# A change to a kernel

A Trainium2 kernel in raw Bass. Each change is traced through the code before it is run; then its result is given, and at the end why.

## The inputs

The reference program's inputs, by name, type and shape:

~~~text
x: float32 [4, 256, 512]
ctx_4096: float32 [4, 64, 512]
g_xattn: float32 [2]
g_ffn: float32 [2]
L0_xattn_Wq: float32 [512, 4096]
L0_xattn_bq: float32 [4096]
L0_xattn_Wkv: float32 [512, 2048]
L0_xattn_bkv: float32 [2048]
L0_xattn_Wo: float32 [4096, 512]
L0_xattn_bo: float32 [512]
L0_ffn_w_gate_up: float32 [2752, 512]
L0_ffn_w_down: float32 [512, 1376]
L1_xattn_Wq: float32 [512, 4096]
L1_xattn_Wk: float32 [512, 1024]
L1_xattn_Wv: float32 [512, 1024]
L1_xattn_Wo: float32 [4096, 512]
L1_xattn_q_norm_w: float32 [128]
L1_xattn_k_norm_w: float32 [128]
L1_ffn_base_W: float32 [512, 512]
L1_ffn_gate_W: float32 [28, 512]
L1_ffn_lora_A: float32 [28, 8, 512]
L1_ffn_lora_B: float32 [28, 512, 8]
~~~

## The kernel

This version passes the check below. Parts that the changes do not touch are left out, as marked.

~~~python
import math
import concourse.bass as bass
from concourse import mybir
from contextlib import ExitStack
F32 = mybir.dt.float32
F32R = mybir.dt.float32r
ALU = mybir.AluOpType
ACT = mybir.ActivationFunctionType
AX = mybir.AxisListType
PART = 128
BATCH, SEQ, HID = 4, 256, 512
CTX = 64
CH = HID // PART
NT = BATCH * SEQ // PART
HD = 128
NKV = 8
GH = 4
# ... lines 18 to 20 left out
NEXP, RANK = 28, 8
LR = NEXP * RANK
LN_EPS, RMS_EPS = 1e-5, 1e-6
# ... lines 24 to 27 left out
def f(ap):
    return ap.bitcast(F32)
def mm3(pe, out, w, m, start, stop):
    pe.matmul(out, w[1], m[0], start=start, stop=False)
    pe.matmul(out, w[0], m[1], start=False, stop=False)
    return pe.matmul(out, w[0], m[0], start=False, stop=stop)
# ... lines 34 to 44 left out
class LayerNorm:
# ... lines 46 to 54 left out
    def pool_rstd(self, pool, c, t):
# ... lines 56 to 58 left out
        pool.tensor_scalar(k.ln_nb[:, t:t + 1], k.ln_mv[:, t, 0:1], -1.0, None, ALU.mult).then_inc(self.ms, 1)
        pool.wait_ge(self.ms, 2 * m + 1)
        pool.tensor_tensor(k.ln_rs[:, t:t + 1], k.ln_rs[:, t:t + 1], k.minus_half[:, 0:1], ALU.pow).then_inc(self.ms, 1)
        pool.wait_ge(self.ms, 2 * m + 2)
        pool.tensor_tensor(k.ln_nb[:, t:t + 1], k.ln_nb[:, t:t + 1], k.ln_rs[:, t:t + 1], ALU.mult).then_inc(self.rstd, 1)
    def act_norm(self, act, c, t):
        k, m = self.k, NT * c + t
        act.wait_ge(self.rstd, m + 1)
        if m >= 2:
            act.wait_ge(self.turned, m - 1)
        n = HID - 1 if c == 0 else HID
        act.activation(k.xn_tok[:, t % 2, 0:n], k.x[:, t, 0:n], ACT.Identity, bias=k.ln_nb[:, t:t + 1],
                       scale=k.ln_rs[:, t:t + 1]).then_inc(self.xn, 1)
# ... lines 72 to 79 left out
    def act_hi(self, act, c, t, bank):
        k, m = self.k, NT * c + t
        act.wait_ge(self.turned, m + 1)
        act.activation(k.xnT[0][:, :, t * PART:(t + 1) * PART], bank.rearrange("p (c q) -> p c q", c=CH),
                       ACT.Copy).then_inc(self.hi_done, 1)
    def dve_lo(self, dve, c, t, bank):
        k, m = self.k, NT * c + t
        dve.wait_ge(self.hi_done, m + 1)
        dve.tensor_tensor(k.xnT[1][:, :, t * PART:(t + 1) * PART], bank.rearrange("p (c q) -> p c q", c=CH),
                          f(k.xnT[0][:, :, t * PART:(t + 1) * PART]), ALU.subtract).then_inc(self.split, 1)
def attn0_phase(nc, k, sem, ln):
    in_ctx, in_x, in_small = sem("in_ctx"), [sem(f"in_x{t}") for t in range(4)], sem("in_small")
    ident0, ident, gates, gbo_done, ctx_hi, ctx_lo, xn_one, bo_added = (
        sem(n) for n in ("ident0", "ident", "gates", "gbo", "ctx_hi", "ctx_lo", "xn_one", "bo_added"))
    kv_in, q_in, o_in, kv_hi, q_hi, o_hi, kv_lo, q_lo, o_lo, bias_in = (
        sem("a0_" + n) for n in ("kv_in", "q_in", "o_in", "kv_hi", "q_hi", "o_hi", "kv_lo", "q_lo", "o_lo", "bias_in"))
# ... lines 96 to 103 left out
    ORDER = sum(OWN_PREP.values(), []) + sum(NEXT_PREP.values(), [])
    FILLS, OWN = len(ORDER), sum(map(len, OWN_PREP.values()))
    HEAD = FILLS - OWN
    LN_TILES = 4
    HEAD_ORDER = [("kv", 0), ("kv", 1)] + [("wk", j) for j in range(8)] + [("vw", 0, 0)]
# ... lines 109 to 119 left out
    def place(base, fill):
        if base is None:
            at = slot = HEAD_ORDER.index(fill)
        else:
            at, slot = base + ORDER.index(fill), HEAD + ORDER.index(fill)
# ... lines 125 to 144 left out
    def sync(sp):
# ... lines 146 to 163 left out
        sp.wait_ge(q_lo, NKV * CONV["q"])
# ... lines 165 to 167 left out
    def gpsimd(pool):
# ... lines 169 to 171 left out
        def lo_piece(kind, g, i):
            s = piece(kind, i)
            pool.wait_ge(hi_of[kind], CONV[kind] * g + i + 1)
            pool.tensor_tensor(wts[kind][1][:, s], raw[kind][:, s], f(wts[kind][0][:, s]), ALU.subtract).then_inc(lo_of[kind], 1)
# ... lines 176 to 209 left out
        def body(g, nxt):
            for t in range(NT):
# ... lines 212 to 215 left out
                pool.tensor_tensor(p, p, spread(k.rinv0[:, t % 4, :]), ALU.mult).then_inc(p_ready, 1)
# ... lines 217 to 222 left out
                if isinstance(g, int) and g == 0:
                    pool.tensor_tensor(k.x[:, t, :], k.x[:, t, :], k.gbo[:, :], ALU.add).then_inc(bo_added, 1)
        pool.memset(k.ident[:, :], 0.0).then_inc(ident0, 1)
        pool.memset(k.minus_half[:, :], -0.5)
        pool.wait_ge(ident0, 1)
        pool.affine_select(out=k.ident[:, :], in_=k.ident[:, :], compare_op=ALU.not_equal, fill=1.0,
                           base=0, pattern=[[-1, PART]], channel_multiplier=1).then_inc(ident, 1)
        pool.wait_ge(ctx_hi, 1)
        pool.tensor_tensor(k.ctxT[1][:, :], k.xn_tok[:, :, :].rearrange("p a b -> p (a b)"), f(k.ctxT[0][:, :]),
                           ALU.subtract).then_inc(ctx_lo, 1)
# ... lines 233 to 244 left out
    def vector(dve):
        def head_kv():
# ... lines 247 to 250 left out
            dve.tensor_tensor(k.w_kv[1][:, :], k.raw_kv[:, 0:KVW], f(k.w_kv[0][:, :]), ALU.subtract).then_inc(kv_lo, CONV["kv"])
        def head_q():
# ... lines 253 to 261 left out
            dve.tensor_copy(k.w_q[0][:, :], k.raw_q[:, :]).then_inc(q_hi, CONV["q"])
            dve.wait_ge(q_hi, CONV["q"])
            dve.tensor_tensor(k.w_q[1][:, :], k.raw_q[:, :], f(k.w_q[0][:, :]), ALU.subtract).then_inc(q_lo, CONV["q"])
# ... lines 265 to 267 left out
        def prep(base, fill):
            (at, bank), kind = place(base, fill), fill[0]
            dve.wait_ge(prep_hi, at + 1)
# ... lines 271 to 288 left out
        def x_add(g, t):
# ... lines 290 to 292 left out
            dve.scalar_tensor_tensor(out=k.x[:, t, :], in0=o_bank[t % 2], scalar=k.gate[:, 0:1],
                                     in1=k.x[:, t, :], op0=ALU.mult, op1=ALU.add).then_inc(x_done, 1)
        def body(g, nxt):
            base = HEAD + FILLS * g
            for s in range(NT + 3):
# ... lines 298 to 316 left out
                if 2 <= s < NT + 2:
                    t = s - 2
                    dve.wait_ge(pt_hi, n - 1)
                    dve.tensor_tensor(k.pT0[1][:, t % 2, :], pt_bank[:, 0:256], f(k.pT0[0][:, t % 2, :]),
                                      ALU.subtract).then_inc(pt_lo, 1)
# ... lines 322 to 353 left out
    def scalar(act):
        def prep(base, fill):
            (at, bank), kind = place(base, fill), fill[0]
            act.wait_ge(prep_full, at + 1)
# ... lines 358 to 376 left out
        def body(g, nxt):
            base = HEAD + FILLS * g
            for s in range(NT + 3):
# ... lines 380 to 384 left out
                if 2 <= s < NT + 2:
                    act.wait_ge(pt_full, n - 1)
                    act.activation(k.pT0[0][:, s % 2, :], pt_bank[:, 0:256], ACT.Copy).then_inc(pt_hi, 1)
# ... lines 388 to 403 left out
        act.activation(k.gbo[:, :], k.bo[:, :], ACT.Copy, scale=k.gate[:, 0:1]).then_inc(gbo_done, 1)
# ... lines 405 to 420 left out
    def tensor(pe):
        def prep(base, fill, g):
            (at, bank), kind = place(base, fill), fill[0]
            if not (isinstance(at, int) and at < 3):
                pe.wait_ge(prep_free, at - 2)
# ... lines 426 to 432 left out
            elif kind == "wk":
                c, hp = divmod(fill[1], 2)
                if fill[1] == 0:
                    pe.wait_ge(prep_free, place(base, ("kv", 0))[0] + 1)
                    pe.wait_ge(q_lo, CONV["q"] * (g + 1))
# ... lines 438 to 497 left out
        pe.wait_ge(ident, 1)
# ... lines 499 to 514 left out
def ffn0_loads(k, sem):
# ... lines 516 to 543 left out
    def w_lo(eng, n):
        raw, hi, lo = chunk(n)
        eng.wait_ge(k.gu_whi, n + 1)
        eng.tensor_tensor(lo, raw, f(hi), ALU.subtract).then_inc(k.gu_wlo, 1)
    k.gu_whi = sem("f0_gu_whi")
    k.ffn0_gate_up, k.ffn0_down, k.ffn0_slices, k.ffn0_w_hi, k.ffn0_w_lo = gate_up, down, slices, w_hi, w_lo
def ffn0_phase(nc, k, sem, ln):
# ... lines 551 to 561 left out
    def ln_tiles(n):
        if 0 <= n < 3:
            return 1, 5 + n, o_bank[n]
        if IC + 1 <= n < IC + 5:
            return 2, n - IC - 1, o_bank[n - IC - 1]
        return None
    with nc.Block() as block:
# ... lines 569 to 581 left out
        def _(pool):
            def dn(i):
# ... lines 584 to 586 left out
                pool.tensor_tensor(k.w_dn[1][p, i, :], raw[p, (i - i0) * HID:(i - i0 + 1) * HID],
                                   f(k.w_dn[0][p, i, :]), ALU.subtract).then_inc(dn_lo, 1)
            for n, (half, i) in enumerate(STEPS):
# ... lines 590 to 597 left out
                pool.tensor_tensor(k.hT[1][p, i, :], k.f_h[p, n % 2, :], f(k.hT[0][p, i, :]), ALU.subtract).then_inc(h_lo, 1)
# ... lines 599 to 603 left out
        def _(dve):
# ... lines 605 to 613 left out
            for n, (half, i) in enumerate(STEPS):
# ... lines 615 to 621 left out
                dve.scalar_tensor_tensor(out=k.f_a[p, s, :], in0=k.f_tanh[p, s, :], scalar=1.0, in1=gate_bank[s][p, :],
                                         op0=ALU.add, op1=ALU.mult).then_inc(a_done, 1)
# ... lines 624 to 626 left out
                dve.scalar_tensor_tensor(out=k.f_h[p, s, :], in0=k.f_a[p, s, :], scalar=0.5, in1=up_bank[s][p, :],
                                         op0=ALU.mult, op1=ALU.mult).then_inc(h_done, 1)
# ... lines 629 to 632 left out
                if i == IC - 1:
                    for j in range(4):
                        dve.wait_ge(o_full, 4 * half + j + 1)
                        t = 4 * half + j
                        dve.scalar_tensor_tensor(out=k.x[:, t, :], in0=o_bank[j][:, :], scalar=k.gate[:, 2:3],
                                                 in1=k.x[:, t, :], op0=ALU.mult, op1=ALU.add).then_inc(x_done, 1)
# ... lines 639 to 646 left out
        def _(act):
            def hi(n):
# ... lines 649 to 651 left out
                act.activation(k.hT[0][p, i, :], k.f_h[p, n % 2, :], ACT.Copy).then_inc(h_hi, 1)
# ... lines 653 to 696 left out
def attn1_loads(k, sem):
# ... lines 698 to 701 left out
    def split_kv(dve):
        dve.wait_ge(k.a1_in["kv"], 16)
        dve.tensor_copy(k.w_kv[0][:, :], raw["kv"]).then_inc(k.a1_kv_whi, 2)
        dve.wait_ge(k.a1_kv_whi, 2)
        dve.tensor_tensor(k.w_kv[1][:, :], raw["kv"], f(k.w_kv[0][:, :]), ALU.subtract).then_inc(k.a1_kv_wlo, 2)
    k.a1_kv_whi, k.a1_kv_wlo = sem("a1_kv_whi"), sem("a1_kv_wlo")
# ... lines 708 to 721 stand in the diff
    def sems(*names):
        return [sem("a1_" + n) for n in names]
# ... lines 724 to 742 stand in the diff
            "q": [w[:, :, :].rearrange("p a b -> p (a b)") for w in k.w_q],
            "o": [w[:, :, :].rearrange("p a b -> p (a b)") for w in k.w_o]}
    cols = {"kv": CH * 2 * HD, "q": CH * GH * HD, "o": GH * HID}
    raw = {"kv": k.raw_kv, "q": k.raw_q, "o": k.raw_o}
    arrived = k.a1_in
    whi, wlo = {"kv": kv_whi, "q": q_whi, "o": o_whi}, {"kv": kv_wlo, "q": q_wlo, "o": o_wlo}
    def y_start(b):
        return (0, 8, 15, 23)[b]
    def y_bank(b, kind, j=0):
        order = ["kv"] + (["cx"] if b % 2 == 0 else []) + ["q0", "q1", "pv0", "pv1", "d0", "d1"]
# ... lines 753 to 766 stand in the diff
        return ap.rearrange("p (b k) -> p b k", b=2)
# ... lines 768 to 775 stand in the diff
    def weights(kind, g, i):
        s = piece(kind, i)
        if kind == "kv" and isinstance(g, int) and g == NKV:
            c = slice(2 * i, 2 * i + 2)
            return k.raw_ag[:, c, :], k.w_ag[0][:, c, 0:LR + NEXP], k.w_ag[1][:, c, 0:LR + NEXP]
# ... lines 781 to 787 left out
    ffn1 = Ffn1(k, sem, ln, free={"kv": kv_wlo, "q": q_wlo, "exp": exp_done, "scores": s_full, "w_kv": kv_full,
                                  "turned": t_split, "x": x_added, "whi": kv_whi}, conv=CONV, units=UNITS)
    with nc.Block() as block:
# ... lines 791 to 801 left out
        def _(pool):
            def p_scale(n, j):
# ... lines 804 to 806 left out
                pool.tensor_tensor(p, p, k.rinv[:, stat(j)].unsqueeze(2).to_broadcast([PART, 2, KEYS]),
                                   ALU.mult).then_inc(p_scaled_pool, 1)
            def body(g, first, nxt):
                for b in range(BATCH):
                    n = BATCH * g + b
                    pool.wait_ge(ssk_ready, n + 1)
                    pool.tensor_tensor(k.rk[:, :], k.ssk[:, :], k.rms_eps[:, 0:3], ALU.add).then_inc(rk_ms, 1)
                    pool.wait_ge(rk_ms, n + 1)
                    pool.tensor_tensor(k.rk[:, :], k.rk[:, :], k.minus_half[:, 0:3], ALU.pow).then_inc(rk_ready, 1)
# ... lines 816 to 826 stand in the diff
                for t in range(4, NT):
                    ln.pool_rstd(pool, 3, t)
            loop(pool, body, tail)
        @block.vector
        def _(dve):
            def w_lo(kind, g, i):
                src, hi, lo = weights(kind, g, i)
                dve.wait_ge(whi[kind], CONV[kind] * g + i + 1)
                dve.tensor_tensor(lo, src, f(hi), ALU.subtract).then_inc(wlo[kind], 1)
            def t_lo(n, b, j):
                hp, kt = divmod(j, 3)
                bank = x_bank(b, "t", j)
                dve.wait_ge(t_hi, 6 * (n - 1) + j + 1)
# ... lines 840 to 842 left out
                else:
                    for i in range(2):
                        last = dve.tensor_tensor(k.pT[0][halves[1 - i], 2, 2 * hp + i, :], bank[halves[i], 0:SEQ],
                                                 f(k.pT[0][halves[i], 2, 2 * hp + i, :]), ALU.subtract)
                last.then_inc(t_split, 1)
            def pv_lo(n, b, hp):
                dve.wait_ge(pv_hi, 2 * (n - 1) + hp + 1)
                dve.tensor_tensor(k.oT[1][:, 2 * hp:2 * hp + 2, :],
                                  y_bank(b, "pv", hp)[:, :].rearrange("p (h q) -> p h q", h=2),
                                  f(k.oT[0][:, 2 * hp:2 * hp + 2, :]), ALU.subtract).then_inc(pv_split, 1)
            def x_add(n, b, j):
                t = 2 * ((b - 1) % BATCH) + j
# ... lines 855 to 868 stand in the diff
                if j == 0:
                    dve.wait_ge(rq_ready, n + 1)
                dve.wait_ge(mx_ready, 4 * n + j + 1)
                dve.scalar_tensor_tensor(out=k.nb[:, stat(j)], in0=k.mx[:, stat(j)], scalar=-1.0, in1=k.rq[:, stat(j)],
                                         op0=ALU.mult, op1=ALU.mult).then_inc(nb_ready, 1)
            def scale_p(n, j):
                tile, hp = PAIRS[j]
                dve.wait_ge(exp_done, 4 * n + j + 1)
                dve.reciprocal(k.rinv[:, stat(j)], k.rs[:, stat(j)]).then_inc(rinv_ready, 1)
# ... lines 878 to 886 stand in the diff
                    n, prev = BATCH * g + b, not (first and b == 0)
                    dve.wait_ge(kv_hi, n + 1)
                    bank = y_bank(b, "kv")[:, :].rearrange("p (t n) -> p t n", t=2)
                    dve.tensor_tensor(k.v[1][:, b, 0:2, :], bank[:, :, HD:2 * HD], f(k.v[0][:, b, 0:2, :]),
                                      ALU.subtract).then_inc(kv_split, 1)
                    if b % 2 == 0:
                        dve.wait_ge(cx_hi, 2 * g + b // 2 + 1)
                        for i in range(2):
                            for half in (slice(0, 64), slice(64, PART)):
# ... lines 896 to 898 left out
                        last.then_inc(cx_split, 1)
# ... lines 900 to 905 left out
                    for i in range(nk):
                        last = dve.tensor_tensor_reduce(k.dump[:, 2 * GH + i, :], k.k_raw[:, i, :], k.k_raw[:, i, :], 1.0, 0.0,
                                                        ALU.mult, ALU.add, k.ssk[:, i:i + 1])
                    last.then_inc(ssk_ready, 1)
                    if not nxt and b >= 2:
                        ln.dve_stats(dve, 3, 2 * b - 4)
                        ln.dve_stats(dve, 3, 2 * b - 3)
                    if not prev:
                        ln.dve_stats(dve, 2, 6)
# ... lines 915 to 920 stand in the diff
                    last.then_inc(k_scaled, 1)
# ... lines 922 to 934 stand in the diff
                                                    in1=f(k.kT[0][:, b, CTX:KEYS]), op0=ALU.mult, op1=ALU.subtract)
                    if b % 2 == 0:
                        for at in (slice(0, CTX), slice(KEYS, KEYS + CTX)):
                            last = dve.scalar_tensor_tensor(
# ... lines 939 to 951 stand in the diff
                    if split_next:
                        w_lo("kv", g + 1, 0)
                    scale_p(n, 0)
                    if split_next:
                        w_lo("kv", g + 1, 1)
                    if prev:
                        x_add(n, b, 0)
                    for i, tile in enumerate(ln_tiles(n)):
# ... lines 960 to 978 left out
            def tail(n):
# ... lines 980 to 998 left out
                dve.wait_ge(x_added, 2 * n - 1)
# ... lines 1000 to 1004 left out
                dve.wait_ge(x_added, 2 * n)
# ... lines 1006 to 1022 left out
            dve.tensor_tensor(flat["q"][1][:, :], raw["q"][:, :], f(flat["q"][0][:, :]),
                              ALU.subtract).then_inc(wlo["q"], CONV["q"])
            dve.wait_ge(stats_set, 1)
            loop(dve, body, tail)
        @block.scalar
        def _(act):
            def t_evac(n, b, j):
                hp, kt = divmod(j, 3)
                bank = x_bank(b, "t", j)
                act.wait_ge(t_full, 6 * (n - 1) + j + 1)
                if kt < 2:
                    last = act.activation(k.pT[0][:, kt, 2 * hp:2 * hp + 2, :], bank.rearrange("p (h q) -> p h q", h=2), ACT.Copy)
                else:
                    for i in range(2):
                        last = act.activation(k.pT[0][halves[i], 2, 2 * hp + i, :], bank[halves[i], 0:SEQ], ACT.Copy)
                last.then_inc(t_hi, 1)
            def pv_evac(n, b, hp):
# ... lines 1040 to 1045 stand in the diff
                act.activation(hi, src, ACT.Copy).then_inc(whi[kind], 1)
            def body(g, first, nxt):
                for b in range(BATCH):
                    n, prev = BATCH * g + b, not (first and b == 0)
                    split_next = b == BATCH - 1
                    act.wait_ge(kv_full, n + 1)
                    bank = y_bank(b, "kv")[:, :].rearrange("p (t n) -> p t n", t=2)
                    act.activation(k.k_raw[:, 0:2, :], bank[:, :, 0:HD], ACT.Copy)
                    act.activation(k.v[0][:, b, 0:2, :], bank[:, :, HD:2 * HD], ACT.Copy).then_inc(kv_hi, 1)
                    if b % 2 == 0:
                        act.wait_ge(cx_full, 2 * g + b // 2 + 1)
                        act.activation(k.k_raw[:, 2, :], y_bank(b, "cx")[:, 0:HD], ACT.Copy)
                        for i in range(2):
                            for half in (slice(0, 64), slice(64, PART)):
                                last = act.activation(k.v[0][half, b + i, 2, :],
                                                      y_bank(b, "cx")[64 * i:64 * i + 64, HD:2 * HD], ACT.Copy)
                        last.then_inc(cx_hi, 1)
# ... lines 1063 to 1076 stand in the diff
                    if b % 2 == 0:
                        for at in (slice(0, CTX), slice(KEYS, KEYS + CTX)):
                            last = act.activation(k.kT[0][:, b:b + 2, at], two(bank[:, SEQ:SEQ + 2 * CTX]),
                                                  ACT.Copy, scale=k.qkw[:, 0:1])
# ... lines 1081 to 1096 stand in the diff
                        if split_next and j == 2:
                            w_hi("q", g + 1, 2)
                            w_hi("q", g + 1, 3)
                        if b == 0 and j == 3:
                            if not first:
                                act.wait_ge(d_full, 2 * n)
# ... lines 1103 to 1111 stand in the diff
                        if j == 1:
                            for i, tile in enumerate(ln_tiles(n)):
                                ln.act_hi(act, *tile, ln_bank(b, i))
            def tail(n):
                ffn1.act_ag(act, 0)
# ... lines 1117 to 1136 left out
                for s in range(3, NT):
# ... lines 1138 to 1142 left out
                    if s == 3:
                        ln.act_norm(act, 3, 7)
                ffn1.act_hgT(act, NT - 1)
            loop(act, body, tail)
        @block.tensor
        def _(pe):
            def turn(n, b, j, alone=False):
                hp, kt = divmod(j, 3)
# ... lines 1151 to 1162 stand in the diff
                    pe.wait_ge(t_split, 6 * (n - 1) + j - 1)
                bank = x_bank(b, "t", j)
                if kt == 2:
                    for tile in range(2):
                        last = pe.transpose(bank[:, tile * PART:(tile + 1) * PART],
                                            p_pair(tile, hp)[:, SEQ:SEQ + 2 * CTX], k.ident[:, :])
                else:
                    for hh in range(2):
                        for tile in range(2):
                            last = pe.transpose(bank[:, (2 * hh + tile) * PART:(2 * hh + tile + 1) * PART],
                                                k.p1[:, tile, 2 * hp + hh, CTX * hh + kt * PART:CTX * hh + (kt + 1) * PART],
                                                k.ident[:, :])
                last.then_inc(t_full, 1)
            def p_v(n, b, hp, alone=False):
# ... lines 1177 to 1183 stand in the diff
                for w in (k.v[1], k.v[0]):
                    last = pe.matmul(y_bank(b, "pv", hp)[:, :], w[:, pb, 2, :], k.pT[0][:, 2, 2 * hp:2 * hp + 2, :],
                                     start=False, stop=w is k.v[0])
                last.then_inc(pv_full, 1)
            def out(n, b, j):
                pe.wait_ge(pv_split, 2 * n)
                for h in range(GH):
                    last = mm3(pe, y_bank(b, "d", j)[:, :], [w[:, h, j * PART:(j + 1) * PART] for w in k.oT],
                               [w[:, h, :] for w in k.w_o], h == 0, h == GH - 1)
                last.then_inc(d_full, 1)
            def scores(n, b, j):
# ... lines 1195 to 1206 stand in the diff
                for b in range(BATCH):
                    n, prev = BATCH * g + b, not (first and b == 0)
                    deep = not (first and b < 2)
                    if b == 0:
                        pe.wait_ge(kv_wlo, CONV["kv"] * (g + 1))
                    if deep:
                        pe.wait_ge(x_added, 2 * (n - 2) + 1)
                    for tile in range(2):
                        t = 2 * b + tile
                        for c in range(CH):
                            last = mm3(pe, y_bank(b, "kv")[:, tile * 256:tile * 256 + 256],
                                       [w[:, c, t * PART:(t + 1) * PART] for w in k.xnT],
                                       [w[:, c, :] for w in w_kv3], c == 0, c == CH - 1)
                    last.then_inc(kv_full, 1)
                    if deep:
                        pe.wait_ge(x_added, 2 * (n - 2) + 2)
                    if b % 2 == 0:
                        for c in range(CH):
                            last = mm3(pe, y_bank(b, "cx")[:, 0:256], [w[:, c, b * CTX:(b + 2) * CTX] for w in ctx4],
                                       [w[:, c, :] for w in w_kv3], c == 0, c == CH - 1)
# ... lines 1227 to 1246 stand in the diff
                        turn(n, b, 5)
                        p_v(n, b, 0)
                        pe.wait_ge(t_split, 6 * (n - 1) + 5)
                    pe.wait_ge(k_scaled, n + 1)
                    nk = 3 if b % 2 == 0 else 2
# ... lines 1252 to 1273 stand in the diff
                        if b == 1:
                            pe.wait_ge(o_wlo, CONV["o"] * (g + 1))
                        out(n, b, 0)
                    scores(n, b, 2)
                    if prev:
                        out(n, b, 1)
# ... lines 1280 to 1289 stand in the diff
                turn(n, 0, 4, alone=True)
                turn(n, 0, 5, alone=True)
                pe.wait_ge(x_added, 2 * (n - 1))
                p_v(n, 0, 0, alone=True)
                ffn1.pe_ag(pe, 2)
                p_v(n, 0, 1, alone=True)
                ffn1.pe_base(pe, 2)
# ... lines 1297 to 1302 left out
                pe.wait_ge(x_added, 2 * n - 1)
                ln.pe_turn(pe, 3, 5, ffn1.ln_bank(5))
                ffn1.pe_low_rank(pe, 1)
                for s in range(3, NT):
                    if s == 4:
                        pe.wait_ge(x_added, 2 * n)
# ... lines 1309 to 1319 left out
def ffn1_loads(k, sem):
    k.f1_in = {"kv": k.a1_in["kv"], "q": k.a1_in["q"], "o": sem("f1_in_o")}
    def load(sp, kind):
        done = k.f1_in[kind]
        if kind == "kv":
            sp.dma_start(k.raw_kv[:, 0:CH * (LR + NEXP)], k.d["w_ag"]).then_inc(done, 16)
        elif kind == "q":
            sp.dma_start(k.raw_q[:, :], k.d["w_base"]).then_inc(done, 16)
        else:
            sp.dma_start(k.raw_o[:, 0:HID], k.d["w_b"][0:PART, :]).then_inc(done, 16)
            sp.dma_start(k.raw_o[0:LR - PART, HID:2 * HID], k.d["w_b"][PART:LR, :]).then_inc(done, 16)
    k.ffn1_load = load
def ffn1_views(k):
# ... lines 1333 to 1342 stand in the diff
        ap = small[:, at[0]:at[0] + n]
        at[0] += 16 * math.ceil(n / 16)
        return ap.bitcast(dtype) if dtype else ap
    def twice(n, dtype=None):
# ... lines 1347 to 1351 left out
class Ffn1:
    def __init__(self, k, sem, ln, free, conv, units):
        self.k, self.ln, self.free, self.conv, self.units = k, ln, free, conv, units
        (self.b_hi, self.b_lo, self.pad, self.ag_full, self.ag_out, self.o_full, self.t_full, self.t_hi, self.t_lo,
         self.x_done, self.stored, self.route, self.t_gap, self.exp_done, self.hg_done, self.iota_set) = (
            sem("f1_" + n) for n in ("b_hi", "b_lo", "pad", "ag_full", "ag_out", "o_full", "t_full", "t_hi", "t_lo",
# ... lines 1358 to 1369 left out
    def pool_weights(self, pool):
# ... lines 1371 to 1379 left out
        pool.tensor_copy(k.w_b[0][0:low, 1, :], k.raw_o[0:low, HID:2 * HID]).then_inc(self.b_hi, 1)
        pool.wait_ge(self.b_hi, 1)
        pool.tensor_tensor(k.w_b[1][:, 0, :], k.raw_o[:, 0:HID], f(k.w_b[0][:, 0, :]), ALU.subtract)
        pool.tensor_tensor(k.w_b[1][0:low, 1, :], k.raw_o[0:low, HID:2 * HID], f(k.w_b[0][0:low, 1, :]),
                           ALU.subtract).then_inc(self.b_lo, 1)
# ... lines 1385 to 1391 left out
    def dve_top(self, dve, s):
# ... lines 1393 to 1396 left out
        dve.tensor_scalar(k.gap[u], k.top[u][:, 1:2], k.top[u][:, 0:1], None, ALU.subtract).then_inc(self.t_gap, 1)
        self.link(dve, dve.max_index(k.idx[u], k.top[u], logits))
        self.link(dve, dve.tensor_copy(k.idxf[u], k.idx[u][:, 0:2]))
    def dve_gates(self, dve, s):
# ... lines 1401 to 1409 left out
        if s >= 2:
            dve.wait_ge(self.t_full, s - 1)
        dve.tensor_tensor(k.hg[:, u, :].rearrange("p (e r) -> p e r", r=RANK),
                          k.ag[:, u, 0:LR].rearrange("p (e r) -> p e r", r=RANK),
                          k.gm[u].unsqueeze(2).to_broadcast([PART, NEXP, RANK]), ALU.mult).then_inc(self.hg_done, 1)
    def dve_hgT(self, dve, s):
        k, u, low = self.k, s % 2, LR - PART
        dve.wait_ge(self.t_hi, s + 1)
        dve.tensor_tensor(k.hgT[1][:, u, 0, :], self.t_bank[:, 0:PART], f(k.hgT[0][:, u, 0, :]), ALU.subtract)
        dve.tensor_tensor(k.hgT[1][0:low, u, 1, :], self.t_bank[0:low, PART:2 * PART], f(k.hgT[0][0:low, u, 1, :]),
                          ALU.subtract).then_inc(self.t_lo, 1)
    def dve_out(self, dve, t):
        k = self.k
        dve.wait_ge(self.o_full, t + 1)
        dve.scalar_tensor_tensor(out=k.x[:, t, :], in0=self.o_bank[t % 3], scalar=k.gate[:, 3:4], in1=k.x[:, t, :],
                                 op0=ALU.mult, op1=ALU.add).then_inc(self.x_done, 1)
    def act_ag(self, act, s):
# ... lines 1427 to 1430 left out
        act.activation(k.ag[:, s % 2, :], self.ag_bank[:, 0:256], ACT.Copy).then_inc(self.ag_out, 1)
    def act_exp(self, act, s):
        k, u = self.k, s % 2
        act.wait_ge(self.t_gap, s + 1)
        act.activation(k.eg[u], k.gap[u], ACT.Exp).then_inc(self.exp_done, 1)
    def act_hgT(self, act, s):
        k, u, low = self.k, s % 2, LR - PART
        act.wait_ge(self.t_full, s + 1)
        act.activation(k.hgT[0][:, u, 0, :], self.t_bank[:, 0:PART], ACT.Copy)
        act.activation(k.hgT[0][0:low, u, 1, :], self.t_bank[0:low, PART:2 * PART], ACT.Copy).then_inc(self.t_hi, 1)
# ... lines 1441 to 1454 left out
    def pe_base(self, pe, s):
        k = self.k
        tok = slice(s * PART, (s + 1) * PART)
        if s == 0:
            pe.wait_ge(self.free["q"], self.conv["q"] * (NKV + 1))
        if s == 1:
            pe.wait_ge(self.free["exp"], 4 * self.units)
        if s >= 3:
            pe.wait_ge(self.x_done, s - 2)
        for c in range(CH):
            mm3(pe, self.o_bank[s % 3], [w[:, c, tok] for w in k.xnT], [w[:, c, :] for w in k.w_base], c == 0, False)
    def pe_hgT(self, pe, s):
# ... lines 1467 to 1473 left out
        pe.transpose(self.t_bank[0:low, PART:2 * PART], k.hg[:, s % 2, PART:LR], k.ident[:, :]).then_inc(self.t_full, 1)
# ... lines 1475 to 1482 left out
def build(nc, d, out):
    k = Kernel()
    k.d = d
    with ExitStack() as stack:
        def sem(name):
            return stack.enter_context(nc.semaphore(name))
        def sb(scope, name, shape, dtype=F32):
            return scope.enter_context(nc.sbuf_tensor(name, [PART] + shape, dtype, align_bytes=64))
        def pair(scope, name, shape):
            return [sb(scope, name + part, shape, F32R) for part in ("_hi", "_lo")]
        k.x = sb(stack, "x", [NT, HID])
        k.ctxT = pair(stack, "ctxT", [CH * BATCH * CTX])
        k.xnT = pair(stack, "xnT", [CH, BATCH * SEQ])
        k.ident = sb(stack, "ident", [PART])
        k.minus_half = sb(stack, "minus_half", [16])
# ... lines 1498 to 1501 left out
        k.psum = stack.enter_context(nc.psum_tensor("psum", [PART, 8 * 512], F32))
        k.bank = [k.psum[:, n * 512:(n + 1) * 512] for n in range(8)]
# ... lines 1504 to 1508 left out
        ln = LayerNorm(k, sem)
# ... lines 1510 to 1584 left out
~~~

## The check

Each version is built for the chip and then run in the instruction-level simulator with its race detector on. The run must end, and the outputs must be finite and agree with the reference within bounds. A version can fail by a data race, a semaphore race, a deadlock, NaN or inf, wrong values, a read of memory that it has not written, or a refusal by the build. The simulator fills memory that was never written with NaN and refuses most reads of bytes that still belong to an earlier tile. The race detector takes semaphore waits and drains, with what follows from them, as order. Queue order serves between TensorE's matmuls and transposes, except in the row-tile case below; on another engine it does not order a compute instruction's write after an earlier compute instruction's read, whatever the distance. It also counts as data races, when nothing orders them, two engines on one PSUM bank and 32-partition quadrant, reads included; two matmuls from different row tiles of one tiling mode into one bank and quadrant; and two Pool instructions in which different Q7 cores both read or both write the same 16 partitions, the cores being counted from each operand's start partition. A wait on an engine's compute instruction covers its earlier compute instructions. Most reads of SBUF or PSUM bytes last written under another tensor's name are refused, padding included.

## Change 1, to the kernel above

~~~diff
--- before.py
+++ after.py
@@ -708,14 +708,14 @@
     k.attn1_load, k.attn1_split_kv = load, split_kv
 def attn1_buffers(k, scope, sb, pair):
     k.w_q, k.w_o = pair(scope, "w1q", [CH, GH * HD]), pair(scope, "w1o", [GH, HID])
-    k.qT = pair(scope, "qT1", [2, GH, PART])
+    k.qT = pair(scope, "qT1", [GH, SEQ])
     k.kT = pair(scope, "kT1", [BATCH, CTX + SEQ + CTX])
     k.v = pair(scope, "v1", [BATCH, 3, HD])
     k.pT = pair(scope, "pT1", [3, GH, SEQ])
     k.oT = pair(scope, "oT1", [GH, SEQ])
-    k.q_raw, k.k_raw = sb(scope, "q_raw", [2, GH * HD]), sb(scope, "k_raw", [3, HD])
+    k.q_sq, k.k_raw = sb(scope, "q_sq", [2, 2 * SEQ]), sb(scope, "k_raw", [3, HD])
     k.p1 = sb(scope, "p1", [2, GH, SEQ + CTX])
-    k.dump, k.rms_eps = sb(scope, "dump", [2 * GH + 3, HD]), sb(scope, "rms_eps", [2 * GH])
+    k.dump, k.rms_eps, k.one = sb(scope, "dump", [2 * GH + 3, HD]), sb(scope, "rms_eps", [3]), sb(scope, "one", [1])
     k.ssk, k.rk = sb(scope, "ssk", [3]), sb(scope, "rk", [3])
     k.ssq, k.rq, k.mx, k.nb, k.rs, k.rinv = (sb(scope, n, [2 * GH]) for n in ("ssq", "rq", "mx", "nb", "rs", "rinv"))
 def attn1_phase(nc, k, sem, ln):
@@ -724,19 +724,19 @@
     q_whi, o_whi, q_wlo, o_wlo = sems("q_whi", "o_whi", "q_wlo", "o_wlo")
     kv_whi, kv_wlo = k.a1_kv_whi, k.a1_kv_wlo
     kv_full, kv_hi, kv_split, cx_full, cx_hi, cx_split = sems("kv_full", "kv_hi", "kv_split", "cx_full", "cx_hi", "cx_split")
-    q_full, q_copied, pv_full, pv_hi, pv_split, d_full, x_added = sems(
-        "q_full", "q_copied", "pv_full", "pv_hi", "pv_split", "d_full", "x_added")
-    t_full, t_hi, t_split, kt_full, kt_hi, kt_split, qt_full, qt_hi, qt_split = sems(
-        "t_full", "t_hi", "t_split", "kt_full", "kt_hi", "kt_split", "qt_full", "qt_hi", "qt_split")
-    ssk_ready, rk_ms, rk_ready, k_scaled, ssq_ready, rq_ms, rq_ready = sems(
-        "ssk", "rk_ms", "rk", "k_scaled", "ssq", "rq_ms", "rq")
+    q_full, q_squared, pv_full, pv_hi, pv_split, d_full, x_added = sems(
+        "q_full", "q_squared", "pv_full", "pv_hi", "pv_split", "d_full", "x_added")
+    t_full, t_hi, t_split, kt_full, kt_hi, kt_split, qt_hi, qt_split = sems(
+        "t_full", "t_hi", "t_split", "kt_full", "kt_hi", "kt_split", "qt_hi", "qt_split")
+    ssk_ready, rk_ms, rk_ready, k_scaled, ssq_full, ssq_ready, rq_ready = sems(
+        "ssk", "rk_ms", "rk", "k_scaled", "ssq_full", "ssq", "rq")
     s_full, mx_ready, nb_ready, exp_done, rinv_ready, p_scaled, stats_set, p_scaled_pool = sems(
         "s_full", "mx", "nb", "exp", "rinv", "p_scaled", "stats_set", "p_scaled_pool")
     CONV = {"kv": 2, "q": 4, "o": 4}
     KEYS, UNITS = SEQ + CTX, NKV * BATCH
     bx, by = k.bank[4:6], k.bank[6:8]
     halves = (slice(0, 64), slice(64, PART))
-    PAIRS = [(0, 0), (0, 1), (1, 0), (1, 1)]
+    PAIRS = [(0, 0), (1, 0), (0, 1), (1, 1)]
     ctx4 = [w[:, :].rearrange("p (c n) -> p c n", c=CH) for w in k.ctxT]
     w_kv3 = [w[:, :].rearrange("p (c n) -> p c n", c=CH) for w in k.w_kv]
     flat = {"kv": k.w_kv,
@@ -753,14 +753,14 @@
         name = kind if kind in ("kv", "cx") else f"{kind}{j}"
         return by[(y_start(b) + order.index(name)) % 2]
     def x_bank(b, kind, j=0):
-        at = {"t": j, "k": 6, "q": 7 + j}[kind]
-        return bx[(9 * b + at) % 2]
+        at = {"t": j, "k": 6, "ssq": 7}[kind]
+        return bx[at % 2]
     def ln_tiles(n):
         if not isinstance(n, int):
             return []
         return {0: [(2, 6), (2, 7)], UNITS - 2: [(3, 0), (3, 1)], UNITS - 1: [(3, 2), (3, 3)]}.get(n, [])
     def ln_bank(b, i):
-        return bx[(9 * b + 1 + i) % 2] if b < BATCH else bx[i]
+        return bx[i]
     def s_pair(j):
         return k.psum[:, (j % 2) * 1024:(j % 2) * 1024 + 1024].rearrange("p (h n) -> p h n", h=2)[:, :, 0:KEYS]
     def two(ap):
@@ -768,8 +768,7 @@
     def p_pair(tile, hp):
         return k.p1[:, tile, 2 * hp:2 * hp + 2, :].rearrange("p h n -> p (h n)")
     def stat(j):
-        tile, hp = PAIRS[j]
-        return slice(tile * GH + 2 * hp, tile * GH + 2 * hp + 2)
+        return slice(2 * j, 2 * j + 2)
     def piece(kind, i):
         n = cols[kind] // CONV[kind]
         return slice(i * n, (i + 1) * n)
@@ -816,11 +815,10 @@
                     for tile in ln_tiles(n):
                         ln.pool_rstd(pool, *tile)
                     pool.wait_ge(ssq_ready, n + 1)
-                    pool.tensor_tensor(k.rq[:, :], k.ssq[:, :], k.rms_eps[:, :], ALU.add).then_inc(rq_ms, 1)
-                    pool.wait_ge(rq_ms, n + 1)
-                    pool.tensor_tensor(k.rq[:, :], k.rq[:, :], k.minus_half[:, 0:8], ALU.pow).then_inc(rq_ready, 1)
+                    pool.tensor_tensor(k.rq[:, :], k.ssq[:, :], k.minus_half[:, 0:8], ALU.pow).then_inc(rq_ready, 1)
                     p_scale(n, 0)
             pool.memset(k.rms_eps[:, :], HD * RMS_EPS)
+            pool.memset(k.one[:, :], 1.0)
             pool.memset(k.ssk[:, :], 1.0).then_inc(stats_set, 1)
             def tail(n):
                 ffn1.pool_weights(pool)
@@ -855,14 +853,11 @@
                 dve.wait_ge(d_full, 2 * (n - 1) + j + 1)
                 dve.scalar_tensor_tensor(out=k.x[:, t, :], in0=y_bank(b, "d", j)[:, :], scalar=k.gate[:, 1:2],
                                          in1=k.x[:, t, :], op0=ALU.mult, op1=ALU.add).then_inc(x_added, 1)
-            def q_squares(n, b, tile):
-                dve.wait_ge(q_copied, 2 * n + tile + 1)
-                for h in range(GH):
-                    q = k.q_raw[:, tile, h * HD:(h + 1) * HD]
-                    last = dve.tensor_tensor_reduce(k.dump[:, tile * GH + h, :], q, q, 1.0, 0.0, ALU.mult, ALU.add,
-                                                    k.ssq[:, tile * GH + h:tile * GH + h + 1])
-                if tile == 1:
-                    last.then_inc(ssq_ready, 1)
+            def q_lo(n, b, hp):
+                dve.wait_ge(qt_hi, 2 * n + hp + 1)
+                dve.tensor_tensor(k.qT[1][:, 2 * hp:2 * hp + 2, :],
+                                  y_bank(b, "q", hp)[:, :].rearrange("p (h q) -> p h q", h=2),
+                                  f(k.qT[0][:, 2 * hp:2 * hp + 2, :]), ALU.subtract).then_inc(qt_split, 1)
             def row_max(n, j):
                 dve.wait_ge(s_full, 4 * n + j + 1)
                 dve.tensor_reduce(k.mx[:, stat(j)], s_pair(j), AX.X, ALU.max).then_inc(mx_ready, 1)
@@ -878,9 +873,9 @@
                 if j == 0:
                     return
                 dve.wait_ge(rinv_ready, 4 * n + j + 1)
-                for h in (2 * hp, 2 * hp + 1):
-                    last = dve.tensor_scalar(k.p1[:, tile, h, :], k.p1[:, tile, h, :],
-                                             k.rinv[:, tile * GH + h:tile * GH + h + 1], None, ALU.mult)
+                for hh in range(2):
+                    p = k.p1[:, tile, 2 * hp + hh, :]
+                    last = dve.tensor_scalar(p, p, k.rinv[:, 2 * j + hh:2 * j + hh + 1], None, ALU.mult)
                 last.then_inc(p_scaled, 1)
             def body(g, first, nxt):
                 for b in range(BATCH):
@@ -915,6 +910,7 @@
                         ln.dve_stats(dve, 2, 7)
                     if prev:
                         t_lo(n, b, 1)
+                    q_lo(n, b, 0)
                     dve.wait_ge(rk_ready, n + 1)
                     for i in range(nk):
                         last = dve.tensor_scalar(k.k_raw[:, i, :], k.k_raw[:, i, :], k.rk[:, i:i + 1], None, ALU.mult)
@@ -922,13 +918,14 @@
                     if prev:
                         t_lo(n, b, 2)
                         t_lo(n, b, 3)
-                    q_squares(n, b, 0)
+                    q_lo(n, b, 1)
                     if prev:
                         t_lo(n, b, 4)
                         t_lo(n, b, 5)
-                    q_squares(n, b, 1)
-                    if prev:
                         pv_lo(n, b, 0)
+                    dve.wait_ge(ssq_full, n + 1)
+                    dve.tensor_scalar(k.ssq[:, :], x_bank(b, "ssq")[:, 0:2 * GH], HD * RMS_EPS, None,
+                                      ALU.add).then_inc(ssq_ready, 1)
                     dve.wait_ge(kt_hi, n + 1)
                     bank = x_bank(b, "k")
                     last = dve.scalar_tensor_tensor(out=k.kT[1][:, b, CTX:KEYS], in0=bank[:, 0:SEQ], scalar=k.qkw[:, 0:1],
@@ -939,13 +936,8 @@
                                 out=k.kT[1][:, b:b + 2, at], in0=two(bank[:, SEQ:SEQ + 2 * CTX]), scalar=k.qkw[:, 0:1],
                                 in1=f(k.kT[0][:, b:b + 2, at]), op0=ALU.mult, op1=ALU.subtract)
                     last.then_inc(kt_split, 1)
-                    for tile in range(2):
-                        dve.wait_ge(qt_hi, 2 * n + tile + 1)
-                        dve.tensor_tensor(k.qT[1][:, tile, :, :],
-                                          x_bank(b, "q", tile)[:, :].rearrange("p (h q) -> p h q", h=GH),
-                                          f(k.qT[0][:, tile, :, :]), ALU.subtract).then_inc(qt_split, 1)
-                        if prev and tile == 0:
-                            pv_lo(n, b, 1)
+                    if prev:
+                        pv_lo(n, b, 1)
                     split_next = b == BATCH - 1
                     row_max(n, 0)
                     row_max(n, 1)
@@ -1040,6 +1032,13 @@
                 act.wait_ge(pv_full, 2 * (n - 1) + hp + 1)
                 act.activation(k.oT[0][:, 2 * hp:2 * hp + 2, :],
                                y_bank(b, "pv", hp)[:, :].rearrange("p (h q) -> p h q", h=2), ACT.Copy).then_inc(pv_hi, 1)
+            def q_hi(n, b, hp):
+                act.wait_ge(q_full, 2 * n + hp + 1)
+                act.activation(k.qT[0][:, 2 * hp:2 * hp + 2, :],
+                               y_bank(b, "q", hp)[:, :].rearrange("p (h q) -> p h q", h=2), ACT.Copy).then_inc(qt_hi, 1)
+            def q_square(n, b, hp):
+                act.wait_ge(qt_split, 2 * n + hp + 1)
+                act.activation(k.q_sq[:, hp, :], y_bank(b, "q", hp)[:, :], ACT.Square).then_inc(q_squared, 1)
             def w_hi(kind, g, i):
                 src, hi, _ = weights(kind, g, i)
                 act.wait_ge(arrived[kind], 16 * g + 16)
@@ -1063,14 +1062,15 @@
                     for j in range(6):
                         if prev:
                             t_evac(n, b, j)
-                            if j == 5:
-                                pv_evac(n, b, 0)
                         if split_next and j in (2, 4):
                             w_hi("kv", g + 1, j // 2 - 1)
                         if j in (1, 3):
-                            act.wait_ge(q_full, 2 * n + j // 2 + 1)
-                            act.activation(k.q_raw[:, j // 2, :], y_bank(b, "q", j // 2)[:, :], ACT.Copy)\
-                               .then_inc(q_copied, 1)
+                            if j == 3:
+                                q_square(n, b, 0)
+                            q_hi(n, b, j // 2)
+                    q_square(n, b, 1)
+                    if prev:
+                        pv_evac(n, b, 0)
                     act.wait_ge(kt_full, n + 1)
                     bank = x_bank(b, "k")
                     last = act.activation(k.kT[0][:, b, CTX:KEYS], bank[:, 0:SEQ], ACT.Copy, scale=k.qkw[:, 0:1])
@@ -1081,16 +1081,10 @@
                     last.then_inc(kt_hi, 1)
                     if split_next:
                         w_hi("q", g + 1, 0)
-                    for tile in range(2):
-                        act.wait_ge(qt_full, 2 * n + tile + 1)
-                        act.activation(k.qT[0][:, tile, :, :],
-                                       x_bank(b, "q", tile)[:, :].rearrange("p (h q) -> p h q", h=GH),
-                                       ACT.Copy).then_inc(qt_hi, 1)
-                        if prev and tile == 0:
-                            pv_evac(n, b, 1)
-                        if tile == 0:
-                            for late in ln_tiles(n):
-                                ln.act_norm(act, *late)
+                    if prev:
+                        pv_evac(n, b, 1)
+                    for late in ln_tiles(n):
+                        ln.act_norm(act, *late)
                     if split_next:
                         w_hi("q", g + 1, 1)
                     for j, (tile, hp) in enumerate(PAIRS):
@@ -1103,9 +1097,9 @@
                             for i in range(CONV["o"]):
                                 w_hi("o", g, i)
                         act.wait_ge(nb_ready, 4 * n + j + 1)
-                        for h in (2 * hp, 2 * hp + 1):
-                            i = tile * GH + h
-                            last = act.activation(k.p1[:, tile, h, :], s_pair(j)[:, h % 2, :], ACT.Exp,
+                        for hh in range(2):
+                            i = 2 * j + hh
+                            last = act.activation(k.p1[:, tile, 2 * hp + hh, :], s_pair(j)[:, hh, :], ACT.Exp,
                                                   bias=k.nb[:, i:i + 1], scale=k.rq[:, i:i + 1],
                                                   accum_out=k.rs[:, i:i + 1])
                         last.then_inc(exp_done, 1)
@@ -1151,12 +1145,12 @@
                 if kt == 0:
                     if hp == 0:
                         pe.wait_ge(p_scaled_pool, n)
-                    pe.wait_ge(p_scaled, 3 * (n - 1) + 2 + hp)
+                    pe.wait_ge(p_scaled, 3 * (n - 1) + 1 + 2 * hp)
                 if ln_tiles(n - 1) and j < 2:
                     c, t = ln_tiles(n - 1)[j]
                     pe.wait_ge(ln.split, NT * c + t + 1)
                 elif j < 2:
-                    pe.wait_ge(qt_split, 2 * n - 1 + j)
+                    pe.wait_ge(ssq_ready if j else kt_split, n)
                 elif j == 4:
                     pe.wait_ge(t_split, 6 * (n - 1) + 4)
                 elif j == 3 or alone and j == 2:
@@ -1177,7 +1171,7 @@
                 pb = (b - 1) % BATCH
                 pe.wait_ge(t_split, 6 * (n - 1) + 3 * (hp + 1))
                 if not alone:
-                    pe.wait_ge(q_copied, 2 * n + hp + 1)
+                    pe.wait_ge(q_squared, 2 * n + hp + 1)
                 for kt in range(2):
                     mm3(pe, y_bank(b, "pv", hp)[:, :], [w[:, pb, kt, :] for w in k.v],
                         [w[:, kt, 2 * hp:2 * hp + 2, :] for w in k.pT], kt == 0, False)
@@ -1195,12 +1189,12 @@
                 tile, hp = PAIRS[j]
                 if j == 0:
                     pe.wait_ge(kt_split, n + 1)
-                if hp == 0:
-                    pe.wait_ge(qt_split, 2 * n + tile + 1)
+                if tile == 0:
+                    pe.wait_ge(qt_split, 2 * n + hp + 1)
                 if not (isinstance(n, int) and 4 * n + j < 2):
                     pe.wait_ge(exp_done, 4 * n + j - 1)
                 for hh in range(2):
-                    last = mm3(pe, s_pair(j)[:, hh, :], [w[:, tile, 2 * hp + hh, :] for w in k.qT],
+                    last = mm3(pe, s_pair(j)[:, hh, :], [w[:, 2 * hp + hh, tile * PART:(tile + 1) * PART] for w in k.qT],
                                [w[:, b, CTX * (1 - hh):CTX * (1 - hh) + KEYS] for w in k.kT], True, True)
                 last.then_inc(s_full, 1)
             def body(g, first, nxt):
@@ -1227,20 +1221,23 @@
                         last.then_inc(cx_full, 1)
                     if b == 0:
                         pe.wait_ge(q_wlo, CONV["q"] * (g + 1))
-                    for tile in range(2):
+                    for hp in range(2):
                         if prev:
-                            turn(n, b, 2 * tile)
-                            turn(n, b, 2 * tile + 1)
+                            turn(n, b, 2 * hp)
+                            turn(n, b, 2 * hp + 1)
                         if b % 2 == 0:
-                            pe.wait_ge(kv_split if tile == 0 else cx_split, n + 1 if tile == 0 else 2 * g + b // 2 + 1)
-                        elif tile == 1:
+                            pe.wait_ge(kv_split if hp == 0 else cx_split, n + 1 if hp == 0 else 2 * g + b // 2 + 1)
+                        elif hp == 1:
                             pe.wait_ge(kv_split, n + 1)
-                        t = 2 * b + tile
-                        for c in range(CH):
-                            if prev and tile == 0 and c == CH - 1:
-                                pe.wait_ge(t_split, 6 * (n - 1) + 1)
-                            last = mm3(pe, y_bank(b, "q", tile)[:, :], [w[:, c, t * PART:(t + 1) * PART] for w in k.xnT],
-                                       [w[:, c, :] for w in k.w_q], c == 0, c == CH - 1)
+                        bank = y_bank(b, "q", hp)
+                        for hh in range(2):
+                            h = 2 * hp + hh
+                            for c in range(CH):
+                                if prev and hp == 0 and hh == 1 and c == CH - 1:
+                                    pe.wait_ge(t_split, 6 * (n - 1) + 1)
+                                last = mm3(pe, bank[:, hh * SEQ:(hh + 1) * SEQ],
+                                           [w[:, c, h * HD:(h + 1) * HD] for w in k.w_q],
+                                           [w[:, c, b * SEQ:(b + 1) * SEQ] for w in k.xnT], c == 0, c == CH - 1)
                         last.then_inc(q_full, 1)
                     if prev:
                         turn(n, b, 4)
@@ -1252,22 +1249,23 @@
                     for i in range(nk):
                         last = pe.transpose(x_bank(b, "k")[:, i * PART:(i + 1) * PART], k.k_raw[:, i, :], k.ident[:, :])
                     last.then_inc(kt_full, 1)
-                    for tile in range(2):
-                        pe.wait_ge(q_copied, 2 * n + tile + 1)
-                        if tile == 1:
-                            pe.wait_ge(kt_split, n + 1)
-                        elif prev:
-                            pe.wait_ge(t_split, 6 * n)
-                        for h in range(GH):
-                            last = pe.transpose(x_bank(b, "q", tile)[:, h * PART:(h + 1) * PART],
-                                                k.q_raw[:, tile, h * HD:(h + 1) * HD], k.ident[:, :])
-                        last.then_inc(qt_full, 1)
-                        if prev and tile == 0:
-                            p_v(n, b, 1)
+                    if not prev:
+                        pe.wait_ge(stats_set, 1)
+                    else:
+                        pe.wait_ge(t_split, 6 * n)
+                    pe.wait_ge(q_squared, 2 * n + 2)
+                    for j, (tile, hp) in enumerate(PAIRS):
+                        for hh in range(2):
+                            at = hh * SEQ + tile * PART
+                            last = pe.matmul(x_bank(b, "ssq")[:, 2 * j + hh:2 * j + hh + 1], k.q_sq[:, hp, at:at + PART],
+                                             k.one[:, :], start=True, stop=True)
+                    last.then_inc(ssq_full, 1)
+                    if prev:
+                        p_v(n, b, 1)
                     scores(n, b, 0)
                     scores(n, b, 1)
                     if ln_tiles(n):
-                        pe.wait_ge(qt_split, 2 * n + 2)
+                        pe.wait_ge(ssq_ready, n + 1)
                     for i, tile in enumerate(ln_tiles(n)):
                         ln.pe_turn(pe, *tile, ln_bank(b, i))
                     if prev:
@@ -1280,10 +1278,10 @@
                     scores(n, b, 3)
             def tail(n):
                 ffn1.pe_ag(pe, 0)
-                ffn1.pe_base(pe, 0)
                 turn(n, 0, 0, alone=True)
                 turn(n, 0, 1, alone=True)
                 ffn1.pe_ag(pe, 1)
+                ffn1.pe_base(pe, 0)
                 turn(n, 0, 2, alone=True)
                 turn(n, 0, 3, alone=True)
                 ffn1.pe_base(pe, 1)
@@ -1333,10 +1331,10 @@
     k.raw_ag = k.raw_kv[:, 0:CH * (LR + NEXP)].rearrange("p (c n) -> p c n", c=CH)
     k.w_ag = [w[:, :].rearrange("p (c n) -> p c n", c=CH) for w in k.w_kv]
     k.w_base = k.w_q
-    k.w_b = [w[:, :, :, :].rearrange("p t h q -> p t (h q)") for w in k.qT]
+    k.w_b = [w[:, :, :].rearrange("p (t h) q -> p t (h q)", t=2) for w in k.qT]
     spare = k.kT[0][:, :, :].rearrange("p b n -> p (b n)")
     k.hgT = [spare[:, i * 512:(i + 1) * 512].rearrange("p (u c n) -> p u c n", u=2, c=2) for i in range(2)]
-    k.ag, k.hg = k.q_raw[:, :, 0:256], k.q_raw[:, :, 256:256 + LR]
+    k.ag, k.hg = k.q_sq[:, :, 0:256], k.q_sq[:, :, 256:256 + LR]
     small = k.dump[:, :, :].rearrange("p a b -> p (a b)")
     at = [0]
     def cut(n, dtype=None):
~~~

### Trace

1. Hunks in order.
 - Buffers: `qT1` becomes `[GH, SEQ]`, `q_raw` becomes `q_sq` `[2, 512]`, `rms_eps` shrinks to 3, `one` is new.
 - Semaphores: `q_copied`, `qt_full`, `rq_ms` go; `q_squared`, `ssq_full` come. `PAIRS` is reordered.
 - Banks: `x_bank` loses its 9b parity, so t is j%2, k is bx[0], ssq is bx[1]; `ln_bank` is bx[i]. `stat(j)` is 2j..2j+1.
 - Pool: one pow instead of add and pow; memset of `one`.
 - DVE: `q_squares` becomes `q_lo`; an `ssq` evacuation is added; `scale_p` is re-indexed.
 - ACT: `q_hi` and `q_square` replace the copy and the transpose evacuation; exp is re-indexed.
 - PE: q is produced transposed; ssq comes from matmuls against ones; waits in `turn`, `p_v` and `scores` change; in the tail `pe_base(0)` moves after `pe_ag(1)`.
 - Views: `w_b`, `ag`, `hg` follow the new shapes.

2. Shapes of q. `w[:, c, h * HD:(h + 1) * HD]` is a [128,128] stationary and `w[:, c, b * SEQ:(b + 1) * SEQ]` a [128,256] moving operand, so the output is [head dim, tokens], columns hh*256 of a 512-column bank. Does the hh=1 start damage hh=0? The Trainium skill's PSUM page says the first matmul of a group clears bits over the bank, not data. The hh=0 group has ended by then, so its values stay.

3. Banks of q, with `y_start` 0, 8, 15, 23.
 - b=0: kv by0, cx by1, q0 by0, q1 by1, pv0 by0, pv1 by1. b=1: kv by0, q0 by1, q1 by0, pv0 by1, pv1 by0.
 - Even b waits `kv_split` before q0 and `cx_split` before q1; odd b waits `kv_split` before q1, which is kv's bank.
 - For q0 at n=5 the older occupant is d1 of n=4. `x_added` starts at n=1 with two per unit, so n=4 ends at 8, and `2 * (n - 2) + 2` is 8. Ordered.
 - At n=1, not deep, the older occupants are q0 and q1 of n=0; PE passed `q_squared` 2 at n=0.

4. Can two engines meet on a q bank? `q_hi` waits `q_full`, `q_lo` waits `qt_hi`, `q_square` waits `qt_split`, and `p_v` waits `q_squared` 2n+hp+1. It is one chain: ACT, DVE, ACT, PE. The case n=0 has no `p_v`, and step 3 covers its next writer.

5. Banks bx.
 - For n with prev, t0..t5 alternate bx[0], bx[1]. The k transposes on bx[0] follow `t_split` +5, so t4 is read out. ssq on bx[1] follows `t_split` 6n, so t5 is read out.
 - Next unit: turn 0 (bx[0]) waits `kt_split` n and turn 1 (bx[1]) waits `ssq_ready` n, the last readers of k and ssq.
 - With LayerNorm tiles at n=0, 30, 31, `pe_turn` writes bx[0] and bx[1] after scores waited `kt_split` n+1 and after `ssq_ready` n+1. The following turns 0 and 1 wait `ln.split` for tiles 0 and 1, now the same banks.
 - Turn 2 relies on the `t_split` +1 wait, still inside q0 at hh=1, c=3. Turn 4 waits +4, which also covers t3 for turn 5.

6. ssq itself. `k.q_sq[:, hp, at:at + PART]` is [head dim, tokens] and `one` is [128,1], so the product is [128,1] per head at column 2j+hh; eight columns of bx[1] are written and `[0:2 * GH]` reads exactly those. Is `one` written first? At n=0 PE waits `stats_set` 1, incremented by the ssk memset that follows the `one` memset on Pool. By the check's rule a wait on an engine's compute instruction covers its earlier compute instructions. Both operands are fp32 in SBUF and the output is fp32 in PSUM, which is legal. The evacuation has a single PSUM input.

7. Value of rq. Before: (ssq + HD*eps)^-0.5 on Pool. Now DVE adds HD*RMS_EPS and Pool raises to -0.5 with eight `minus_half` columns out of 16. Same formula. `rms_eps[:, 0:3]` still serves rk.

8. Indices. `PAIRS` j=0..3 is (0,0), (1,0), (0,1), (1,1). ssq, mx, nb, rs, rinv and rq all use 2j+hh, and p1 uses `[tile, 2hp+hh]`. Transposing hp=0 needs j=0 (Pool, `p_scaled_pool` n) and j=1, `3(n-1)+1`. hp=1 needs j=2,3: `3(n-1)+3`. The expression `1 + 2 * hp` gives 1 and 3. `scores` waits `qt_split` at tile 0: j=0 for hp 0, j=2 for hp 1. Counts agree.

9. Deadlock, a middle unit.
 - PE: turn 0,1, q0, turn 2,3, q1, turn 4,5, pv0, k, ssq, pv1, scores.
 - ACT: t0, t1, q_hi0, t2, t3, q_sq0, q_hi1, t4, t5, q_sq1, pv0, kt, pv1.
 - DVE: t_lo1, q_lo0, k scale, t_lo2, t_lo3, q_lo1, t_lo4, t_lo5, pv_lo0, ssq, kt, pv_lo1.
 - q0 needs t_lo0, ahead of q_lo0. Turn 4 needs t_lo3, ahead of q_lo1. q_sq0 needs q_lo0, which needs only q_hi0. pv0 needs q_sq0 and t_lo2. ssq needs q_sq1, which needs q_lo1. pv_evac0 needs pv0, issued before k. DVE ssq needs `ssq_full`, which needs nothing of DVE after t_lo5. kt needs `kt_full`, issued before ssq. pv_lo1 needs pv1, after ssq. No cycle.
 - n=0: q0 and q1 need only kv and cx splits; `act_norm` needs Pool's rstd, placed ahead of Pool's ssq wait. The chain runs through.

10. Overwrites across units. qT and q_sq at n are written after `q_full` of n, issued behind scores and ssq of n-1, and the TensorE page says matmuls complete in program order. ssq is rewritten by DVE after it waited `rq_ready` of the earlier unit. rq is rewritten by Pool after `ssq_ready`, issued behind the earlier unit's `scale_p`, which waits `exp_done`; the later `scale_p` calls stand on lines left out. `w_hi("q", ...)` follows ACT's `q_full` 2n+2, so the w_q reads have ended.

11. Tail and views. `w_b` from `(t h) q` keeps t=1 on heads 2,3, the part used by the last scores (j=2,3), as the old tile 1 was. `ag` and `hg` are views of q_sq, under its own name; `ag` is written after `ag_full`, issued on PE behind the last ssq. `pe_base(0)` after `pe_ag(1)`: `act_ag(act, 0)` opens ACT's tail, so a wait of `pe_ag(1)` on it, whose line is left out, would be met. Turns in the tail wait `ln.split` of (3,2) and (3,3), bx[0] and bx[1]. `p_v` alone waits `x_added` 62, both d banks drained.

12. dump. Its first eight rows are no longer written by squares, while the small gate buffers are cut from it. Would something read a byte there before writing it? The printed uses of `idx`, `gap` and `eg` write first; the lines that write `top` and `gm`, the `cut` calls and the pad lines are left out. This stays a small doubt, not a finding.

13. Weighing: no fault found. The riskiest new access is the ssq matmul's write to bx[1] beside the DVE reads of t5; `pe.wait_ge(t_split, 6 * n)` closes it, and `pe.wait_ge(ssq_ready if j else kt_split, n)` closes the reuse. The forecast is a pass, with residual doubt on the left-out tail lines.

Verdict before the run: it passes the check (chance of passing: 85 in 100).

### Result

The version passed the check. It also gave the right result on a Trainium2 chip.

## Why change 1 passed

A near version failed with a data race:

~~~text
PsumBankConflict: PSUM bank conflict (core 0): DVE READ(psum) and the earlier Activation READ(psum) both use PSUM bank 6, partitions 0-31, and nothing orders them: the earlier instruction is Activation instruction #662 and engine DVE is only synchronized with Activation instructions through #661.
Prior Instruction I-5750 : ACT Activation out=[dt.float32@q_sq_set:[[1024, 128], [1, 512]]] in=[dt.float32@psum_set+3072:[[4096, 128], [1, 512]], 0, 1, 0] func=ActivationFunctionType.Square  update:S[a1_q_squared]++1
[cut]
~~~

From that version to this one:

~~~diff
--- before.py
+++ after.py
@@ -1037,5 +1037,6 @@
                 act.activation(k.qT[0][:, 2 * hp:2 * hp + 2, :],
                                y_bank(b, "q", hp)[:, :].rearrange("p (h q) -> p h q", h=2), ACT.Copy).then_inc(qt_hi, 1)
-            def q_square(b, hp):
+            def q_square(n, b, hp):
+                act.wait_ge(qt_split, 2 * n + hp + 1)
                 act.activation(k.q_sq[:, hp, :], y_bank(b, "q", hp)[:, :], ACT.Square).then_inc(q_squared, 1)
             def w_hi(kind, g, i):
@@ -1065,7 +1066,8 @@
                             w_hi("kv", g + 1, j // 2 - 1)
                         if j in (1, 3):
+                            if j == 3:
+                                q_square(n, b, 0)
                             q_hi(n, b, j // 2)
-                        if j in (1, 5):
-                            q_square(b, j // 4)
+                    q_square(n, b, 1)
                     if prev:
                         pv_evac(n, b, 0)
@@ -1170,5 +1172,4 @@
                 pe.wait_ge(t_split, 6 * (n - 1) + 3 * (hp + 1))
                 if not alone:
-                    pe.wait_ge(qt_split, 2 * n + hp + 1)
                     pe.wait_ge(q_squared, 2 * n + hp + 1)
                 for kt in range(2):
~~~

The easiest place to break is a q bank: ACT and DVE both read it. `q_hi` copies it, `q_lo` subtracts from it, `q_square` squares it. `act.wait_ge(qt_split, 2 * n + hp + 1)` in `q_square` holds the Square until `q_lo` has finished, and `q_lo` itself waits `qt_hi`. So the reads go ACT, DVE, ACT, and `p_v` reuses the bank only after `q_squared`.

In the near version `q_square(b, hp)` has no wait and its first call follows `q_hi` directly. The message names that Square: ACT #662, input `psum_set+3072`, and 3072 / 512 is bank 6, which is `by[0]`. Its output has no offset in `q_sq`, so hp is 0. DVE is ordered only through #661, likely the `q_hi` copy that increments `qt_hi`; the DVE reader is likely `q_lo(n, b, 0)`. For hp 0, `y_bank` gives bank 6 at b = 0 (0 + 2) and at b = 3 (23 + 1).

The deciding rule is that two engines may not touch one PSUM bank and quadrant unordered, reads included. It stands in the check and the message, and the Trainium skill's PSUM page measures ACT and DVE reads colliding on trn2. The near version on a chip is not run.

The new ssq bank is ordered by `pe.wait_ge(t_split, 6 * n)` and by turn 1's wait on `ssq_ready`.

The trace in hindsight. Step 4 decided it: its ACT, DVE, ACT, PE chain is the order the near version lacked. Step 13 ranks the ssq write as riskiest, and that access is ordered too. No step's conclusion proves false, but step 9's "need only kv and cx splits" is too narrow: q0 at n=0 also waits `pe.wait_ge(q_wlo, CONV["q"] * (g + 1))`, which DVE meets ahead of its loop. Step 5 does not name turn 3's own wait, which is printed as `pe.wait_ge(t_split, 6 * (n - 1) + j - 1)`; step 10 says the later `scale_p` calls stand on lines left out, and step 11 infers `pe_ag(1)`'s wait. Step 12's doubt about `dump` rests on the unprinted `cut` calls; the pass shows that no never-written byte there was read in the simulator, and settles the doubts of steps 10 and 11 there as well.

To carry over. When a change makes a second engine's read of a PSUM bank join a read on another engine, check that a semaphore wait orders each pair of reads, since on trn2 ScalarE and VectorE reads of one bank and quadrant collide.
